# A change to a kernel

A Trainium2 kernel in raw Bass. Each change is traced through the code before it is run; then its result is given, and at the end why.

## The inputs

From the reference program:

~~~python
kernel_name = 'mk_adj_ffn_d1_adj_r2_300630'
_drawn_inputs = setup_inputs
def setup_inputs(seed: int=0):
    np.random.seed(seed)
    _w = jnp.asarray
    def _rec_inputs():
        import jax
        import jax.numpy as jnp
        _gk = jax.random.key(seed)
        x = -0.0002928 + 1 * jax.random.normal(jax.random.fold_in(_gk, 1), (64, 128, 128), jnp.float32)
        _a = jax.random.bernoulli(jax.random.fold_in(_gk, 2), 0.0625, (64, 128, 128))
        adj = _a.astype(jnp.int32)
        return (x, adj)
    x, adj = _rec_inputs()
    def _L0_gnn_setup():
        import jax, jax.numpy as jnp
        import numpy as np
        NEG_INF = -9000000000000000.0
        ALPHA = 0.2
        key = jax.random.key(seed)
        k1, k2, k3, k4 = jax.random.split(key, 4)
        B, N, Fin, Fout = (8, 1024, 128, 128)
        h = jax.random.normal(k1, (B, N, Fin), dtype=jnp.float32)
        adj = jax.random.randint(k2, (B, N, N), 0, 2, dtype=jnp.int32)
        W = jax.random.normal(k3, (Fin, Fout), dtype=jnp.float32) * 0.05
        a = jax.random.normal(k4, (2 * Fout, 1), dtype=jnp.float32) * 0.05
        return {'h': h, 'adj': adj, 'W': W, 'a': a}
    _L0_gnn_all = _L0_gnn_setup()
    _L0_gnn_in = {k: v for k, v in _L0_gnn_all.items() if k in ('W', 'a')}
    del _L0_gnn_all
    def _L0_ffn_setup():
        import jax, jax.numpy as jnp
        import numpy as np
        B, T, D, H, E = (16, 2048, 128, 256, 8)
        key = jax.random.key(seed)
        ks = jax.random.split(key, 5)
        x = jax.random.normal(ks[0], (B, T, D), dtype=jnp.float32)
        gate_w = jax.random.normal(ks[1], (D, E), dtype=jnp.float32) * 0.02
        gate_b = jnp.zeros((E,), dtype=jnp.float32)
        W1 = jax.random.normal(ks[2], (E, D, H), dtype=jnp.float32) * 0.02
        b1 = jnp.zeros((E, H), dtype=jnp.float32)
        W2 = jax.random.normal(ks[3], (E, H, D), dtype=jnp.float32) * 0.02
        b2 = jnp.zeros((E, D), dtype=jnp.float32)
        return {'x': x, 'gate_w': gate_w, 'gate_b': gate_b, 'W1': W1, 'b1': b1, 'W2': W2, 'b2': b2}
    _L0_ffn_all = _L0_ffn_setup()
    _L0_ffn_in = {k: v for k, v in _L0_ffn_all.items() if k in ('gate_w', 'gate_b', 'W1', 'b1', 'W2', 'b2')}
    del _L0_ffn_all
    return {'x': x, 'adj': adj, 'L0_gnn_W': _L0_gnn_in['W'], 'L0_gnn_a': _L0_gnn_in['a'], 'L0_ffn_gate_w': _L0_ffn_in['gate_w'], 'L0_ffn_gate_b': _L0_ffn_in['gate_b'], 'L0_ffn_W1': _L0_ffn_in['W1'], 'L0_ffn_b1': _L0_ffn_in['b1'], 'L0_ffn_W2': _L0_ffn_in['W2'], 'L0_ffn_b2': _L0_ffn_in['b2']}
def setup_inputs(seed=0):
    import zlib
    import numpy as np
    out = dict(_drawn_inputs(seed))
    spreads = {'L0_ffn_gate_b': (0.0, 0.49), 'L0_ffn_b1': (0.0, 0.8), 'L0_ffn_b2': (0.0, 0.365)}
    factors = {'L0_ffn_gate_w': 2.783, 'L0_ffn_W1': 6.515, 'L0_ffn_W2': 5.918}
    for name, (base, spread) in spreads.items():
        noise = np.random.default_rng([zlib.crc32(name.encode()), seed]).standard_normal(out[name].shape)
        drawn = base * np.exp(spread * noise) if base else spread * noise
        out[name] = jnp.asarray(drawn.astype(out[name].dtype))
    for name, factor in factors.items():
        out[name] = (out[name] * factor).astype(out[name].dtype)
    return out
~~~

## The kernel

This version passes the check below. Parts that the changes do not touch are left out, as marked.

~~~python
from contextlib import ExitStack
import concourse.bass as bass
from concourse import mybir
F32 = mybir.dt.float32
F32R = mybir.dt.float32r
BF16 = mybir.dt.bfloat16
I32 = mybir.dt.int32
ALU = mybir.AluOpType
ACT = mybir.ActivationFunctionType
AX_X = mybir.AxisListType.X
P = 128
GB = 8
E = 8
HC = 2
NC = E * (E - 1) // 2
REGION = 64 * P
NT = 64
NU = 2 * NT + NC - 1
LATE = NC
UP = 160
AHEAD = 6
WORDS = UP // 2
WE = P + 8 + 2 + 8
WK = P + 8 + 2
SHIFT, RSTD, CW, TOK = P, P + 1, P + 2, P + 2 + E
ROW = TOK + 1
B1 = HC * P
W2C = B1 + HC
B2C = W2C + HC * P
WCOLS = B2C + P
XR = 24
WR = 8
HR = 4
XN = 4
ABSENT = -1000.0
XA = 4
XS = 6
TF = 128
FIELD = TF * E
WORD_MAX = ((E - 1) * TF + NT) * FIELD + NT * E + E - 1
HALF_MASK = -(2.0 ** 52)
SLOPE = 0.2
XB = 5
WB = 3
BOUNDED = "a word of the table holds two tiles (0 to 64) and two experts (0 to 7), a field each"
EPS = 1e-5
def build(nc, x, adj, W, a, gate_w, gate_b, W1, b1, W2, b2, out, sorted_rows):
    NG = x.shape[0] // GB
    N_GRAPHS = x.shape[0]
    x_v = x.rearrange("(i g) n d -> i n g d", g=GB)
    adj_v = adj.rearrange("(i g) n m -> i n g m", g=GB)
    out_v = out.rearrange("g n d -> (g n) d")
    with ExitStack() as ctx:
        def sb(name, shape, dt=F32):
            return ctx.enter_context(nc.sbuf_tensor(name, shape, dt))
        def sem(name):
            return ctx.enter_context(nc.semaphore(name))
        wh_ps = ctx.enter_context(nc.psum_tensor("wh_ps", [P, 3, 512], F32))
        at_ps = ctx.enter_context(nc.psum_tensor("at_ps", [P, 3, 512], F32))
        q_ps = ctx.enter_context(nc.psum_tensor("q_ps", [P, 1024], F32))
        ident = sb("ident", [P, P])
        mask_diag = sb("mask_diag", [P, P], BF16)
        mask_rows = sb("mask_rows", [32, P], BF16)
        ones_bf = sb("ones_bf", [P, 512], BF16)
        earlier = sb("earlier", [P, P], BF16)
        selector_raw = sb("selector_raw", [32, 2 * GB, P])
# ... lines 67 to 99 left out
        unit_w = sb("unit_w", [P, WR, W2C])
        unit_x = sb("unit_x", [P, XS, P])
        xnT = sb("xnT", [P, NT + 1, P])
        xin = xnT[:, 1:1 + XB * GB, :].rearrange("n (b g) d -> n b g d", g=GB)
        adj_sb = sb("adj_sb", [P, 2, GB * P], I32)
        mask = sb("mask", [P, 2, GB * P], BF16)
        bn = sb("bn", [P, 2 * GB, 6])
# ... lines 107 to 111 left out
        rstd_start = sb("rstd_start", [P, 4, GB])
        xT = sb("xT", [P, GB, P])
        wh = sb("wh", [P, WB, GB, WK + 1])
        x_gate = sb("x_gate", [P, N_GRAPHS, E])
        s_cols = sb("s_cols", [P, 2, 2, GB], F32R)
        s_rows = sb("s_rows", [32, P], F32R)
        scores = sb("scores", [P, GB * P])
        lrelu = sb("lrelu", [P, GB * P])
        less_max = sb("less_max", [P, GB])
        probs = sb("probs", [P, GB, P])
        probsT = sb("probsT", [P, GB, P])
        rowinv = sb("rowinv", [P, GB])
        rows = sb("rows", [P, N_GRAPHS + 1, ROW])
        logits = sb("logits", [P, N_GRAPHS, E])
        r_exp = sb("r_exp", [P, GB, E])
        key = sb("key", [P, GB, E])
        top = sb("top", [P, GB, E])
        key2 = sb("key2", [P, GB, E])
        top2 = sb("top2", [P, GB, E])
        weight = sb("weight", [P, GB, E])
        small = sb("small", [P, 16, GB])
        chosen = sb("chosen", [P, GB + 1, NC], BF16)
        rank = sb("rank", [P, 2, GB + 1, NC])
        slot = sb("slot", [P, GB, NC])
        pos_f = sb("pos_f", [P, GB])
        pos = sb("pos", [P, N_GRAPHS], I32)
        count = sb("count", [P, NC])
        cum = sb("cum", [P, 2, NC])
        before = sb("before", [P, NC])
        skip = sb("skip", [P, NC])
        passed = sb("passed", [P, 16, NC])
        row_f = sb("row_f", [P, 16])
        row_of = sb("row_of", [P, NT], I32)
        bounds = sb("bounds", [P, 2])
        until = sb("until", [P, NC])
# ... lines 147 to 157 left out
        hid = sb("hid", [P, HR, HC, P])
# ... lines 159 to 198 left out
        rows_sorted = sem("rows_sorted")
# ... lines 200 to 207 left out
        xnT_ready = sem("xnT_ready")
        unit_ready = sem("unit_ready")
        up_done = sem("up_done")
        hid_ready = sem("hid_ready")
        down_done = sem("down_done")
        o_added = sem("o_added")
        o_stored = sem("o_stored")
        LS = 4
        LN = 4
        RT = 20
        PL = 3
        def bank(ps, g):
            return ps[:, g // 3, :], g % 3
        def expert_in(word, k):
            return within(word >> 17 if k == 0 else word & (E - 1), E - 1)
        def tile_in(word, k):
            return within((word >> (10 if k == 0 else 3)) & (TF - 1), NT)
        def within(value, most):
            return nc.s_assert_within(value, 0, most, skip_runtime_bounds_check_because=BOUNDED)
        block = ctx.enter_context(nc.Block())
        @block.sync
        def _(sp):
            def load_x(g):
                if g >= XB:
                    sp.wait_ge(x1_ready, g - XB + 1)
                sp.dma_start(xin[:, g % XB, :, :], x_v[g]).then_inc(x_loaded[g % XB], 16)
            def load_adj(g):
                if g >= 2:
                    sp.wait_ge(mask_ready, g - 1)
                sp.dma_start(adj_sb[:, g % 2, :].rearrange("n (g m) -> n g m", g=GB), adj_v[g])\
                    .then_inc(adj_loaded[g % 2], 16)
            load_x(0)
            sp.dma_start(w_raw[:, :], W).then_inc(gnn_loaded, 16)
            sp.dma_start(gate_raw[:, :], gate_w).then_inc(gnn_loaded, 16)
            sp.dma_start(gate_a[:, E:E + 1], a[0:P, :]).then_inc(gnn_loaded, 16)
            sp.dma_start(gate_a[:, E + 1:E + 2], a[P:2 * P, :]).then_inc(gnn_loaded, 16)
            sp.dma_start(b1_rows[:, :], b1.rearrange("e (c p) -> (e c) p", c=HC)).then_inc(gnn_loaded, 16)
            load_adj(0)
            load_x(1)
            load_adj(1)
            load_x(2)
            sp.dma_start(gb_row[:, :], gate_b.rearrange("(o e) -> o e", o=1).broadcast_to([P, E])).then_inc(gb_loaded, 16)
            sp.dma_start(experts[:, :, 0:B1], W1.rearrange("e d h -> d e h")).then_inc(experts_loaded, 16)
            w2_v = W2.rearrange("e (c p) d -> c p e d", c=HC)
            for c in range(HC):
                sp.dma_start(experts[:, :, W2C + c * P:W2C + (c + 1) * P], w2_v[c]).then_inc(experts_loaded, 16)
            b2_v = b2.rearrange("(o e) d -> o e d", o=1)
            sp.wait_ge(filled, 2)
            for k in range(3):
                sp.dma_start(b2_raw[32 * k:32 * k + 1, :, :], b2_v).then_inc(b2_loaded, 16)
            load_x(3)
            load_x(4)
            for g in range(2, NG):
                load_adj(g)
                if g + 3 < NG:
                    load_x(g + 3)
            sp.wait_ge(o_stored, 16 * NT)
        @block.gpsimd
        def _(pool):
            def rstd_of_start(g):
                pool.wait_ge(start_step, LS * g + LS)
                nc.gpsimd.tensor_tensor(rstd_start[:, g, :], stat_start[:, 4, :], minus_half[:, 0:GB], ALU.pow)\
                    .then_inc(rstd_start_ready, 1)
# ... lines 271 to 291 left out
            nc.gpsimd.iota(region_i[:, :], pattern=[[REGION, NC]], base=0, channel_multiplier=0)
            nc.gpsimd.iota(rows[:, 1:N_GRAPHS + 1, TOK].bitcast(I32), pattern=[[P, N_GRAPHS]], base=0, channel_multiplier=1)
            nc.gpsimd.iota(part_i[:, :], pattern=[[0, 1]], base=0, channel_multiplier=1)
            nc.gpsimd.iota(slot_i[:, :], pattern=[[P, NT]], base=0, channel_multiplier=1)
            nc.gpsimd.iota(unit_i[:, :], pattern=[[1, UP]], base=int(ABSENT), channel_multiplier=0)
            for hi in range(2, E + 1):
                n = hi - 1
                at = n * (hi - 2) // 2
                rising = hi % 2 == 1
                nc.gpsimd.memset(pair[:, 0, at:at + n], float(E - hi))
                nc.gpsimd.iota(class_i[:, at:at + n], pattern=[[1 if rising else -1, n]],
                               base=at if rising else at + n - 1, channel_multiplier=0)
                nc.gpsimd.iota(first_i[:, at:at + n], pattern=[[-1 if rising else 1, n]],
                               base=E - 1 if rising else E - n, channel_multiplier=0).then_inc(consts, 1)
            pool.wait_ge(consts, 13)
            nc.gpsimd.tensor_copy(place[:, :], place_i[:, :])
            nc.gpsimd.tensor_copy(class_no[:, :], class_i[:, :])
            nc.gpsimd.tensor_copy(region[:, :], region_i[:, :])
            nc.gpsimd.tensor_copy(pair[:, 1, :], first_i[:, :])
            nc.gpsimd.tensor_copy(part[:, :], part_i[:, :]).then_inc(consts, 1)
            def sort_rows(first, last):
                for t in range(first, last):
                    nc.gpsimd.indirect_dma_start(
                        out=sorted_rows, out_offset=bass.IndirectOffsetOnAxis(ap=pos[:, t:t + 1], axis=0),
                        in_=rows[:, t + 1, :], in_offset=None).then_inc(rows_sorted, 16)
            def rstd_of(i):
                w = GB if i + 4 >= NG else 2 * GB
                pool.wait_ge(ln_step, LN * i + LN)
                if i >= 2:
                    pool.wait_ge(wh_ready, min(i + 3, NG))
                nc.gpsimd.tensor_tensor(rstd[:, i % 2, 0:w], stat[:, 5, 0:w], minus_half[:, 0:w], ALU.pow)\
                    .then_inc(rstd_ready, 1)
            for g in range(1, 4):
                rstd_of_start(g)
            for i in range(NG):
                if i >= 2:
                    pool.wait_ge(place_step, PL * (i - 1))
                    sort_rows((i - 2) * GB, (i - 2) * GB + 4)
                rstd_of(i)
                if i >= 2:
                    sort_rows((i - 2) * GB + 4, (i - 1) * GB)
            for i in range(NG - 2, NG):
                pool.wait_ge(place_step, PL * (i + 1))
                sort_rows(i * GB, (i + 1) * GB)
            def load_tile(q):
                if q % 16 == 0:
                    pool.wait_ge(rows_known, q // 16 + 1)
                if q >= XR:
                    pool.wait_ge(xn_ready, q - XR + 1)
                nc.gpsimd.indirect_dma_start(
                    out=rows[:, q + 1, :].bitcast(I32), out_offset=None, in_=sorted_rows.bitcast(I32),
                    in_offset=bass.IndirectOffsetOnAxis(ap=row_of[:, q:q + 1], axis=0)).then_inc(tile_loaded[q % XR], 16)
            def store_tile(q):
                pool.wait_ge(o_added, min(2 * q + LATE + 1, NU))
                nc.gpsimd.indirect_dma_start(
                    out=out_v, out_offset=bass.IndirectOffsetOnAxis(ap=rows[:, q + 1, TOK:TOK + 1].bitcast(I32), axis=0),
                    in_=rows[:, q + 1, 0:P], in_offset=None).then_inc(o_stored, 16)
            pool.wait_ge(rows_sorted, 16 * N_GRAPHS)
            first_store = 22
            stored = 0
            for q in range(NT):
                load_tile(q)
                if q >= first_store and (q - first_store) % 2 == 1:
                    store_tile(stored)
                    stored += 1
            for q in range(stored, NT):
                store_tile(q)
        @block.scalar
        def _(act):
            def make_mask(g):
                act.wait_ge(adj_loaded[g % 2], 16 * (g // 2) + 16)
                if g >= 2:
                    act.wait_ge(scores_done, 2 * (g - 1))
                nc.scalar.activation(mask[:, g % 2, :], adj_sb[:, g % 2, :], ACT.Sign, bias=half_col[:, :], scale=-1.0)\
                    .then_inc(mask_ready, 1)
            def copy_xT(g, h):
                act.wait_ge(xT_done, 2 * g + h + 1)
                if g >= 1:
                    act.wait_ge(wh_done, g)
                nc.scalar.activation(xT[:, 4 * h:4 * h + 4, :].rearrange("d g n -> d (g n)"), q_ps[:, h * 512:(h + 1) * 512],
                                     ACT.Copy).then_inc(xT_ready, 1)
            def copy_wh(g):
                act.wait_ge(wh_done, g + 1)
                if g < 4:
                    act.wait_ge(rstd_start_ready, g + 1)
                    by = rstd_start[:, g, :]
                else:
                    act.wait_ge(rstd_ready, g - 3)
                    by = rstd[:, g % 2, GB:2 * GB]
                if g >= WB:
                    act.wait_ge(attn_done, 3 * (g - WB + 1))
                if g == 0:
                    act.wait_ge(consts, 14)
                for k in range(GB):
                    src, o = bank(wh_ps, k)
# ... lines 387 to 392 left out
            def copy_s(g):
                act.wait_ge(s_done, g + 1)
                if g >= 1:
                    act.wait_ge(scores_done, 2 * g)
                nc.scalar.activation(s_rows[:, :], q_ps[0:32, 0:P], ACT.Copy).then_inc(s_ready, 1)
            def copy_scores(g, h):
                act.wait_ge(scores_done, 2 * g + h + 1)
                if g >= 1:
                    act.wait_ge(lrelu_ready, 2 * (g - 1) + h + 1)
                nc.scalar.activation(scores[:, h * 512:(h + 1) * 512], q_ps[:, h * 512:(h + 1) * 512], ACT.Copy)\
                    .then_inc(scores_copied, 1)
            def exp(g):
                if g >= 1:
                    act.wait_ge(probsT_done, 2 * g)
                for k in range(GB):
                    if k % 4 == 0:
                        act.wait_ge(max_ready, 2 * g + 1 + k // 4)
                    last = nc.scalar.activation(probs[:, k, :], lrelu[:, k * P:(k + 1) * P], ACT.Exp,
                                                bias=less_max[:, k:k + 1])
                    if k % 4 == 3:
                        last.then_inc(exp_ready, 1)
            def copy_probsT(g, h):
                act.wait_ge(probsT_done, 2 * g + h + 1)
                if g >= 1 and h == 0:
                    act.wait_ge(attn_done, 3 * g)
                nc.scalar.activation(probsT[:, 4 * h:4 * h + 4, :].rearrange("m g n -> m (g n)"),
                                     q_ps[:, h * 512:(h + 1) * 512], ACT.Copy).then_inc(probsT_ready, 1)
            def exp_router(g):
                act.wait_ge(router_step, RT * g + 5)
                nc.scalar.activation(r_exp[:, :, :], logits[:, g * GB:(g + 1) * GB, :], ACT.Exp).then_inc(router_exp, 1)
            def copy_rank(g):
                act.wait_ge(rank_done, g + 1)
                if g >= 2:
                    act.wait_ge(place_step, PL * (g - 1))
                nc.scalar.activation(rank[:, g % 2, :, :].rearrange("n g c -> n (g c)"), q_ps[:, 0:(GB + 1) * NC], ACT.Copy)\
                    .then_inc(rank_ready, 1)
            act.wait_ge(setup_pe, 2)
            nc.scalar.activation(w_ext[:, 0:P], wh_ps[:, 0, 0:P], ACT.Copy)
            nc.scalar.activation(wT[:, :], wh_ps[:, 0, P:2 * P], ACT.Copy)
            nc.scalar.activation(w_ext[:, WK:WE], wh_ps[:, 0, 2 * P:2 * P + E], ACT.Copy)
            nc.scalar.activation(gate_a[:, 0:E], wh_ps[:, 0, 2 * P:2 * P + E], ACT.Copy).then_inc(setup_act, 1)
            act.wait_ge(setup_pe, 3)
            nc.scalar.activation(w_ext[:, P:WK], wh_ps[:, 1, 0:E + 2], ACT.Copy).then_inc(setup_act, 1)
            nc.scalar.activation(experts[:, :, B1:B1 + HC],
                                 wh_ps[:, 1, 16:16 + E * HC].rearrange("p (e c) -> p e c", e=E), ACT.Copy)\
# ... lines 438 to 467 left out
                    copy_rank(i - 2)
                if i >= 1:
                    exp_router(i - 1)
                if i + 3 < NG:
                    copy_xT(i + 3, 0)
                    copy_xT(i + 3, 1)
                if i + 2 < NG:
                    make_mask(i + 2)
            copy_rank(NG - 2)
            exp_router(NG - 1)
            copy_rank(NG - 1)
            def gelu(n):
                act.wait_ge(up_done, n + 1)
                if n >= HR:
                    act.wait_ge(down_done, n - HR + 1)
                for c in range(HC):
                    last = nc.scalar.activation(hid[:, n % HR, c, :], wh_ps[:, n % 3, c * P:(c + 1) * P], ACT.Gelu,
                                                bias=unit_w[:, n % WR, B1 + c:B1 + c + 1])
                last.then_inc(hid_ready, 1)
            def normalise(q):
                act.wait_ge(tile_loaded[q % XR], 16 * (q // XR) + 16)
                if q >= XN:
                    act.wait_ge(xnT_done, q - XN + 1)
                t = rows[:, q + 1, :]
                nc.scalar.activation(xn[:, q % XN, :], t[:, 0:P], ACT.Identity, bias=t[:, SHIFT:SHIFT + 1],
                                     scale=t[:, RSTD:RSTD + 1]).then_inc(xn_ready, 1)
            def copy_xnT(q):
                act.wait_ge(xnT_done, q + 1)
                nc.scalar.activation(xnT[:, q + 1, :], q_ps[:, (q % 2) * 512:(q % 2) * 512 + P], ACT.Copy)\
                    .then_inc(xnT_ready, 1)
            for q in range(5):
                normalise(q)
                if q >= 2:
                    copy_xnT(q - 2)
            for n in range(NU):
                gelu(n)
                if n % 2 == 0:
                    if n // 2 + 3 < NT:
                        copy_xnT(n // 2 + 3)
                    if n // 2 + 5 < NT:
                        normalise(n // 2 + 5)
        @block.vector
        def _(dve):
            def stats_at_start(g):
                dve.wait_ge(x_loaded[g], 16)
                for k in range(GB):
                    last = nc.vector.bn_stats(bn_start[:, g, k, :], xin[:, g, k, :])
                last.then_inc(start_step, 1)
                if g >= 1:
                    dve.wait_ge(rstd_start_ready, g)
# ... lines 518 to 529 left out
            def split_s(g):
                dve.wait_ge(wh_ready, g + 1)
                if g >= 1:
                    dve.wait_ge(s_done, g)
                cols = wh[:, g % WB, :, P + E:P + E + 2].rearrange("n g w -> n w g")
                nc.vector.tensor_copy(s_cols[:, 0, :, :], cols).then_inc(split_step, 1)
                dve.wait_ge(split_step, 2 * g + 1)
                nc.vector.tensor_tensor(s_cols[:, 1, :, :], cols, s_cols[:, 0, :, :].bitcast(F32), ALU.subtract)\
                    .then_inc(split_step, 1)
            def leaky(g, h):
                cols = slice(h * 512, (h + 1) * 512)
                dve.wait_ge(scores_copied, 2 * g + h + 1)
                if g >= 1:
                    dve.wait_ge(exp_ready, 2 * (g - 1) + h + 1)
                nc.vector.scalar_tensor_tensor(out=lrelu[:, cols], in0=scores[:, cols], scalar=SLOPE, in1=scores[:, cols],
                                               op0=ALU.mult, op1=ALU.max).then_inc(lrelu_ready, 1)
            def row_max(g, h):
                dve.wait_ge(lrelu_ready, 2 * g + h + 1)
                nc.vector.tensor_reduce(less_max[:, 4 * h:4 * h + 4],
                                        lrelu[:, h * 512:(h + 1) * 512].rearrange("n (g m) -> n g m", g=4), AX_X, ALU.max,
                                        negate=True).then_inc(max_ready, 1)
            def softmax_shift(g):
                leaky(g, 0)
                leaky(g, 1)
                row_max(g, 0)
                row_max(g, 1)
            def row_sums(g, b):
                n = 3 if b < 2 else 2
                dve.wait_ge(attn_done, 3 * g + b + 1)
                nc.vector.reciprocal(rowinv[:, 3 * b:3 * b + n],
                                     at_ps[:, b, 0:n * (WK + 1)].rearrange("n (k c) -> n k c", k=n)[:, :, WK])\
                    .then_inc(rowinv_ready, 1)
            def x1(g, k):
                if k % 3 == 0:
                    dve.wait_ge(rowinv_ready, 3 * g + k // 3 + 1)
                src, o = bank(at_ps, k)
                last = nc.vector.scalar_tensor_tensor(
                    out=rows[:, 1 + g * GB + k, 0:P], in0=src[:, o * (WK + 1):o * (WK + 1) + P],
                    scalar=rowinv[:, k:k + 1], in1=xin[:, g % XB, k, :], op0=ALU.mult, op1=ALU.add)
                if k == GB - 1:
                    last.then_inc(x1_ready, 1)
            def gates(g):
                first = g * GB
                nc.vector.tensor_tensor(logits[:, first:first + 6, :].rearrange("n (b k) e -> n b k e", b=2),
                                        at_ps[:, 0:2, 0:3 * (WK + 1)].rearrange("n b (k c) -> n b k c", k=3)[:, :, :, P:P + E],
                                        rowinv[:, 0:6].rearrange("n (b k) -> n b k", b=2)[:, :, :, None]
                                        .broadcast_to([P, 2, 3, E]), ALU.mult)
                nc.vector.tensor_tensor(logits[:, first + 6:first + 8, :],
                                        at_ps[:, 2, 0:2 * (WK + 1)].rearrange("n (k c) -> n k c", k=2)[:, :, P:P + E],
                                        rowinv[:, 6:8, None].broadcast_to([P, 2, E]), ALU.mult).then_inc(logits_ready, 1)
            def of_x1(i, k):
                if k == 0:
                    dve.wait_ge(x1_ready, i + 1)
                last = nc.vector.bn_stats(bn[:, k, :], rows[:, 1 + i * GB + k, 0:P])
                if k == GB - 1 and i + 4 >= NG:
                    last.then_inc(ln_step, 1)
            def of_x(i, k):
                g = i + 4
                if k == 0:
                    dve.wait_ge(x_loaded[g % XB], 16 * (g // XB) + 16)
                last = nc.vector.bn_stats(bn[:, GB + k, :], xin[:, g % XB, k, :])
                if k == GB - 1:
                    last.then_inc(ln_step, 1)
            def norms(i):
                w = GB if i + 4 >= NG else 2 * GB
# ... lines 595 to 612 left out
            def over_e(t):
                return t[:, :, None].broadcast_to([P, GB, E])
            def of(t, g):
                return t[:, g * GB:(g + 1) * GB]
            def step(g, n):
                dve.wait_ge(router_step, RT * g + n)
            def gate_sum(g):
                dve.wait_ge(rstd_ready, g + 1)
                dve.wait_ge(logits_ready, g + 1)
                by = rstd[:, g % 2, 0:GB]
                nc.vector.tensor_tensor(rows[:, 1 + g * GB:1 + (g + 1) * GB, SHIFT:RSTD + 1], minus_mean[:, :, :],
                                        by[:, :, None].broadcast_to([P, GB, 2]), ALU.mult)
                nc.vector.tensor_tensor(of(logits, g), of(logits, g), of(x_gate, g), ALU.add).then_inc(router_step, 1)
            def gate_scale(g):
                step(g, 1)
                nc.vector.tensor_tensor(of(logits, g), of(logits, g), over_e(rstd[:, g % 2, 0:GB]), ALU.mult)\
                    .then_inc(router_step, 1)
            def gate_bias(g):
                step(g, 2)
                nc.vector.tensor_tensor(of(logits, g), of(logits, g), gb_row[:, None, :].broadcast_to([P, GB, E]), ALU.add)\
                    .then_inc(router_step, 1)
            def gate_max(g):
                step(g, 3)
                nc.vector.tensor_reduce(m1, of(logits, g), AX_X, ALU.max).then_inc(router_step, 1)
            def gate_shift(g):
                step(g, 4)
                nc.vector.tensor_tensor(of(logits, g), of(logits, g), over_e(m1), ALU.subtract).then_inc(router_step, 1)
            def first_keys(g):
                step(g, 5)
                nc.vector.scalar_tensor_tensor(out=kk, in0=of(logits, g), scalar=0.0, in1=places, op0=ALU.is_ge, op1=ALU.mult)\
                    .then_inc(router_step, 1)
            def first_place(g):
                step(g, 6)
                nc.vector.tensor_reduce(k1, kk, AX_X, ALU.max).then_inc(router_step, 1)
            def first_is(g):
                step(g, 7)
                nc.vector.tensor_tensor(tt, places, over_e(k1), ALU.is_equal).then_inc(router_step, 1)
            def exp_total(g):
                dve.wait_ge(router_exp, g + 1)
                nc.vector.tensor_reduce(total, ex, AX_X, ALU.add).then_inc(router_step, 1)
            def others(g):
                step(g, 9)
                nc.vector.scalar_tensor_tensor(out=kk, in0=tt, scalar=-2.0, in1=ex, op0=ALU.mult, op1=ALU.add)
                nc.vector.reciprocal(p1, total).then_inc(router_step, 1)
            def second_max(g):
                step(g, 10)
                nc.vector.tensor_reduce(e2, kk, AX_X, ALU.max).then_inc(router_step, 1)
            def second_is(g):
                step(g, 11)
                nc.vector.tensor_tensor(kk2, kk, over_e(e2), ALU.is_ge).then_inc(router_step, 1)
            def second_keys(g):
                step(g, 12)
                nc.vector.tensor_tensor(kk2, kk2, places, ALU.mult)
                nc.vector.tensor_tensor(ww, ex, over_e(p1), ALU.mult).then_inc(router_step, 1)
            def second_place(g):
                step(g, 13)
                nc.vector.tensor_reduce(k2, kk2, AX_X, ALU.max).then_inc(router_step, 1)
            def pair_order(g):
                step(g, 14)
                nc.vector.tensor_tensor(hi, k1, k2, ALU.max)
                nc.vector.tensor_tensor(lo, k1, k2, ALU.min)
                nc.vector.tensor_tensor(tt2, places, over_e(k2), ALU.is_equal).then_inc(router_step, 1)
            def pair_sides(g):
                step(g, 15)
                nc.vector.scalar_tensor_tensor(out=tri, in0=hi, scalar=-3.0, in1=hi, op0=ALU.add, op1=ALU.mult)
                nc.vector.tensor_tensor(tt2, tt2, tt, ALU.add).then_inc(router_step, 1)
            def pair_class(g):
                step(g, 16)
                nc.vector.scalar_tensor_tensor(out=cls, in0=tri, scalar=0.5, in1=lo, op0=ALU.mult, op1=ALU.add)\
                    .then_inc(router_step, 1)
                nc.vector.tensor_tensor(rows[:, 1 + g * GB:1 + (g + 1) * GB, CW:CW + E], tt2, ww, ALU.mult)\
                    .then_inc(router_step, 1)
            def pair_chosen(g):
                step(g, 18)
                nc.vector.tensor_tensor(chosen[:, 0:GB, :], class_no[:, None, :].broadcast_to([P, GB, NC]),
                                        cls[:, :, None].broadcast_to([P, GB, NC]), ALU.is_equal).then_inc(router_step, 2)
            def slots(g):
                dve.wait_ge(rank_ready, g + 1)
                nc.vector.tensor_tensor(slot[:, :, :], rank[:, g % 2, 0:GB, :], chosen[:, 0:GB, :], ALU.mult)\
                    .then_inc(place_step, 1)
            def sum_slots(g):
                dve.wait_ge(place_step, PL * g + 1)
                nc.vector.tensor_reduce(pos_f[:, :], slot[:, :, :], AX_X, ALU.add).then_inc(place_step, 1)
            def store_slots(g):
                dve.wait_ge(place_step, PL * g + 2)
                nc.vector.tensor_copy(pos[:, g * GB:(g + 1) * GB], pos_f[:, :]).then_inc(place_step, 1)
# ... lines 699 to 764 left out
            dve.wait_ge(consts, 2)
            nc.vector.tensor_scalar(centre[:, :], ident[:, :], -1.0 / P, None, ALU.add).then_inc(centre_ready, 1)
            stats_at_start(0)
            dve.wait_ge(consts, 14)
# ... lines 769 to 838 left out
            def table_wait(n):
                dve.wait_ge(table_step, n)
# ... lines 841 to 866 left out
            def find_rows(c):
# ... lines 868 to 870 left out
                nc.vector.tensor_tensor(passed[:, :, :], at[:, :, None].broadcast_to([P, 16, NC]),
                                        after[:, None, :].broadcast_to([P, 16, NC]), ALU.is_ge).then_inc(table_step, 1)
                table_wait(3 * c + 8)
                nc.vector.tensor_tensor(passed[:, :, :], passed[:, :, :], skip[:, None, :].broadcast_to([P, 16, NC]),
# ... lines 875 to 877 left out
                table_wait(3 * c + 10)
                nc.vector.tensor_tensor(row_of[:, 16 * c:16 * c + 16], at, row_f[:, :], ALU.add).then_inc(rows_known, 1)
            for c in range(4):
                find_rows(c)
# ... lines 882 to 895 left out
            table_wait(24)
            with nc.allow_low_precision("a count of experts, 8 at most"):
                nc.vector.tensor_reduce(used_total[:, :], used[:, :], AX_X, ALU.add).then_inc(table_step, 1)
            nc.vector.tensor_tensor(used_before[:, :, :], lower[:, :, :], used[:, None, :].broadcast_to([P, E, E]), ALU.mult)\
                .then_inc(table_step, 1)
            table_wait(26)
# ... lines 902 to 906 left out
            dve.wait_ge(starts_done, 1)
            nc.vector.tensor_tensor(unit_at[:, :], place_in[:, :], wh_ps[:, 2, 0:1].broadcast_to([P, E]), ALU.add)\
                .then_inc(table_step, 1)
            table_wait(29)
            nc.vector.tensor_tensor(units[:, :, :], unit_no[:, None, :].broadcast_to([P, E, UP]),
                                    unit_at[:, :, None].broadcast_to([P, E, UP]), ALU.is_equal).then_inc(table_step, 1)
            dve.wait_ge(table_done, 1)
            nc.vector.tensor_copy(odd_units[0:1, :], wh_ps[0:1, 1, 0:WORDS]).then_inc(table_step, 1)
            table_wait(31)
            nc.vector.scalar_tensor_tensor(out=table[0:1, :], in0=wh_ps[0:1, 0, 0:WORDS], scalar=float(FIELD),
                                           in1=odd_units[0:1, :], op0=ALU.mult, op1=ALU.add).then_inc(table_ready, 1)
            rows_flat = rows[:, :, :].rearrange("n t w -> n (t w)")
            def copy_weights(n, e):
                nc.vector.tensor_copy(unit_w[:, n % WR, :], experts[:, bass.ds(e, 1), 0:W2C]).then_inc(unit_ready, 1)
            def load_word(j):
                return nc.values_load(table[0:1, j:j + 1], engines=[mybir.EngineType.DVE], min_val=0, max_val=WORD_MAX,
                                      skip_runtime_bounds_check_because=BOUNDED)
            def copy_x(n, word):
                tile = tile_in(word, n % 2)
                dve.wait_ge(xnT_ready, min(n // 2 + 1, NT))
                nc.vector.tensor_copy(unit_x[:, n % XS, :], xnT[:, bass.ds(tile, 1), :]).then_inc(unit_ready, 1)
            def combine(n, word):
                tile = tile_in(word, n % 2)
                e = expert_in(word, n % 2)
                dve.wait_ge(down_done, n + 1)
                if n >= 1:
                    dve.wait_ge(o_added, n)
                o = rows[:, bass.ds(tile, 1), 0:P].rearrange("n o d -> n (o d)")
                nc.vector.scalar_tensor_tensor(out=o, in0=at_ps[:, n % 3, 0:P], scalar=rows_flat[:, bass.ds(tile * ROW + e + CW, 1)],
                                               in1=o, op0=ALU.mult, op1=ALU.add).then_inc(o_added, 1)
            dve.wait_ge(table_ready, 1)
            dve.wait_ge(setup_act, 3)
            dve.wait_ge(experts_loaded, 48)
            words = [load_word(j) for j in range(AHEAD // 2 + 1)]
            for n in range(AHEAD):
                copy_weights(n, expert_in(words[n // 2], n % 2))
            for n in range(XA):
                copy_x(n, words[n // 2])
            for j in range((NU + 1) // 2):
                n = 2 * j
                if n + AHEAD < NU:
                    copy_weights(n + AHEAD, expert_in(words[j + AHEAD // 2], 0))
                if n + XA < NU:
                    copy_x(n + XA, words[j + XA // 2])
                combine(n, words[j])
                if n + 1 + AHEAD < NU:
                    copy_weights(n + 1 + AHEAD, expert_in(words[j + AHEAD // 2], 1))
                if n + 2 + AHEAD < NU:
                    words.append(load_word(j + 1 + AHEAD // 2))
                if n + 1 + XA < NU:
                    copy_x(n + 1 + XA, words[j + XA // 2])
                if n + 1 < NU:
                    combine(n + 1, words[j])
        @block.tensor
        def _(pe):
            def keep_busy(count):
                for _ in range(count):
                    nc.tensor.matmul(q_ps[:, 0:512], ones_bf[:, 0:P], ones_bf[:, :], start=True, stop=True)
            pe.wait_ge(filled, 1)
            keep_busy(10)
            pe.wait_ge(centre_ready, 1)
            pe.wait_ge(gnn_loaded, 80)
            nc.tensor.matmul(wh_ps[:, 0, 0:P], centre[:, :], w_raw[:, :], start=True, stop=True)
            nc.tensor.matmul(wh_ps[:, 0, P:2 * P], w_raw[:, :], centre[:, :], start=True, stop=True).then_inc(setup_pe, 1)
            nc.tensor.matmul(wh_ps[:, 0, 2 * P:2 * P + E], centre[:, :], gate_raw[:, :], start=True, stop=True)\
                .then_inc(setup_pe, 1)
            nc.tensor.transpose(wh_ps[:, 1, 16:16 + E * HC], b1_rows[:, :], ident[0:E * HC, 0:E * HC])
            pe.wait_ge(setup_act, 1)
            nc.tensor.matmul(wh_ps[:, 1, 0:E + 2], wT[:, :], gate_a[:, :], start=True, stop=True).then_inc(setup_pe, 1)
            def turn_x(g):
                pe.wait_ge(x_loaded[g % XB], 16 * (g // XB) + 16)
                for h in range(2):
# ... lines 979 to 988 left out
                    for k in range(4 * h, 4 * h + 4):
                        last = nc.tensor.transpose(q_ps[:, k * P:(k + 1) * P], xin[:, g % XB, k, :], ident[:, :])
                    last.then_inc(xT_done, 1)
            def project(g):
                if g >= 1:
                    pe.wait_ge(wh_ready, g)
                else:
                    pe.wait_ge(setup_act, 3)
                for k in range(GB):
                    if k % 4 == 0:
                        pe.wait_ge(xT_ready, 2 * g + 1 + k // 4)
                    dst, o = bank(wh_ps, k)
                    last = nc.tensor.matmul(dst[:, o * WE:(o + 1) * WE], xT[:, k, :], w_ext[:, :], start=True, stop=True)
                last.then_inc(wh_done, 1)
            def score(g):
                pe.wait_ge(split_step, 2 * g + 2)
# ... lines 1005 to 1019 left out
                for h in range(2):
# ... lines 1021 to 1025 left out
                    for k in range(h * 4, (h + 1) * 4):
                        last = nc.tensor.matmul(q_ps[:, k * P:(k + 1) * P], selector[:, GB + k, :], s_rows[:, :],
                                                start=False, stop=(k % 4 == 3))
                    last.then_inc(scores_done, 1)
            def attend(g):
                for h in range(2):
# ... lines 1032 to 1034 left out
                    else:
                        pe.wait_ge(scores_copied, 2 * min(g + 1, NG - 1) + 1 + h)
                    for k in range(4 * h, 4 * h + 4):
                        last = nc.tensor.transpose(q_ps[:, k * P:(k + 1) * P], probs[:, k, :], ident[:, :])
                    last.then_inc(probsT_done, 1)
                if g >= 1:
                    pe.wait_ge(logits_ready, g)
                for h in range(2):
                    pe.wait_ge(probsT_ready, 2 * g + 1 + h)
                    for k in range(4 * h, 4 * h + 4):
# ... lines 1045 to 1047 left out
                        if k in (2, 5, 7):
                            last.then_inc(attn_done, 1)
            def count_ranks(g):
                pe.wait_ge(router_step, RT * (g + 1))
# ... lines 1052 to 1084 left out
            pe.wait_ge(table_step, 25)
            nc.tensor.matmul(wh_ps[:, 2, 0:1], earlier[:, :], used_total[:, :], start=True, stop=True).then_inc(starts_done, 1)
            pe.wait_ge(table_step, 30)
            for odd in range(2):
                for e in range(E):
                    nc.tensor.matmul(wh_ps[0:1, odd, 0:WORDS], value_cols[:, odd, E:E + 1], units[:, e, odd:UP:2], start=(e == 0),
                                     stop=False)
                for e in range(1, E):
                    last = nc.tensor.matmul(wh_ps[0:1, odd, 0:WORDS], value_cols[:, odd, e:e + 1], units[:, e, odd:UP:2],
                                            start=False, stop=(e == E - 1))
            last.then_inc(table_done, 1)
            experts_bf = experts[:, :, :].bitcast(BF16)
            def turn(q):
                pe.wait_ge(xn_ready, q + 1)
                if q >= 2:
                    pe.wait_ge(xnT_ready, q - 1)
                nc.tensor.transpose(q_ps[:, (q % 2) * 512:(q % 2) * 512 + P], xn[:, q % XN, :], ident[:, :]).then_inc(xnT_done, 1)
            def unit_copies(n):
                if n < XA:
                    return AHEAD + n + 1
                return n + 1 + min(n - XA + 1 + AHEAD, NU)
            def up(n):
                pe.wait_ge(unit_ready, unit_copies(n))
                if n >= 3:
                    pe.wait_ge(hid_ready, n - 2)
                for c in range(HC):
                    last = nc.tensor.matmul(wh_ps[:, n % 3, c * P:(c + 1) * P], unit_w[:, n % WR, c * P:(c + 1) * P],
                                            unit_x[:, n % XS, :], start=True, stop=True)
                last.then_inc(up_done, 1)
            def load_word(j):
                return nc.values_load(table[0:1, j:j + 1], engines=[mybir.EngineType.PE], min_val=0, max_val=WORD_MAX,
                                      skip_runtime_bounds_check_because=BOUNDED)
            def down(n, word):
                e = expert_in(word, n % 2)
                pe.wait_ge(hid_ready, n + 1)
                if n == 0:
                    pe.wait_ge(b2_step, 6)
                    pe.wait_ge(experts_loaded, 48)
                if n >= 3:
                    pe.wait_ge(o_added, n - 2)
                b2_rows = experts_bf[0:65, bass.ds(e, 1), 2 * B2C + 1:2 * WCOLS:2]
                nc.tensor.matmul(at_ps[:, n % 3, 0:P], ones_bf[0:65, 0:P], b2_rows, start=True, stop=False)
                for c in range(HC):
                    last = nc.tensor.matmul(at_ps[:, n % 3, 0:P], hid[:, n % HR, c, :],
                                            experts[:, bass.ds(e, 1), W2C + c * P:W2C + (c + 1) * P],
                                            start=False, stop=(c == HC - 1))
                last.then_inc(down_done, 1)
            for q in range(3):
                turn(q)
            pe.wait_ge(table_ready, 1)
            words = [load_word(j) for j in range(2)]
            up(0)
            up(1)
            for j in range((NU + 1) // 2):
                n = 2 * j
                if j + 3 < NT:
                    turn(j + 3)
                if n + 2 < NU:
                    up(n + 2)
                down(n, words[j])
                if n + 3 < NU:
                    up(n + 3)
                if n + 4 < NU:
                    words.append(load_word(j + 2))
                if n + 1 < NU:
                    down(n + 1, words[j])
_INS = ["x", "adj", "L0_gnn_W", "L0_gnn_a", "L0_ffn_gate_w", "L0_ffn_gate_b", "L0_ffn_W1", "L0_ffn_b1", "L0_ffn_W2",
        "L0_ffn_b2"]
def kernel(**inputs):
    import numpy as np
    import concourse.bacc as bacc
    from concourse.bass_utils import run_bass_kernel_spmd
    nc = bacc.Bacc("TRN2", target_bir_lowering=False, num_devices=1)
    arrays, args = {}, []
    for name in _INS:
        v = np.ascontiguousarray(inputs[name])
        arrays[f"in_{name}"] = v
        args.append(nc.dram_tensor(f"in_{name}", v.shape, mybir.dt.from_np(v.dtype), kind="ExternalInput").ap())
    out = nc.dram_tensor("out_x", inputs["x"].shape, F32, kind="ExternalOutput").ap()
    sorted_rows = nc.dram_tensor("sorted_rows", (NC * REGION, ROW), F32, kind="Internal").ap()
    build(nc, *args, out, sorted_rows)
    r = run_bass_kernel_spmd(nc, [arrays], core_ids=[0])
    return r.results[0]["out_x"]
~~~

## The check

Each version is built for the chip and then run in the instruction-level simulator with its race detector on. The run must end, and the outputs must be finite and agree with the reference within bounds. A version can fail by a data race, a semaphore race, a deadlock, NaN or inf, wrong values, a read of memory that it has not written, or a refusal by the build. The simulator fills memory that was never written with NaN and refuses most reads of bytes that still belong to an earlier tile.

## Change 1, to the kernel above

~~~diff
--- before.py
+++ after.py
@@ -24,6 +24,7 @@
 WK = P + 8 + 2
 SHIFT, RSTD, CW, TOK = P, P + 1, P + 2, P + 2 + E
 ROW = TOK + 1
+ROW_STEP = 144
 B1 = HC * P
 W2C = B1 + HC
 B2C = W2C + HC * P
@@ -37,6 +38,7 @@
 XS = 6
 TF = 128
 FIELD = TF * E
+PR = 6
 WORD_MAX = ((E - 1) * TF + NT) * FIELD + NT * E + E - 1
 HALF_MASK = -(2.0 ** 52)
 SLOPE = 0.2
@@ -121,7 +123,7 @@
         probs = sb("probs", [P, GB, P])
         probsT = sb("probsT", [P, GB, P])
         rowinv = sb("rowinv", [P, GB])
-        rows = sb("rows", [P, N_GRAPHS + 1, ROW])
+        rows = sb("rows", [P, N_GRAPHS + 1, ROW_STEP])
         logits = sb("logits", [P, N_GRAPHS, E])
         r_exp = sb("r_exp", [P, GB, E])
         key = sb("key", [P, GB, E])
@@ -220,8 +222,13 @@
             return ps[:, g // 3, :], g % 3
         def expert_in(word, k):
             return within(word >> 17 if k == 0 else word & (E - 1), E - 1)
-        def tile_in(word, k):
-            return within((word >> (10 if k == 0 else 3)) & (TF - 1), NT)
+        def tile_times(word, k, size):
+            if k == 0:
+                return within((word & ((TF - 1) * FIELD)) // 64 * (size * 64 // FIELD), NT * size)
+            return within((word & ((TF - 1) * E)) * (size // E), NT * size)
+        def of_unit(ps, n, width):
+            half = n // 3 % 2
+            return ps[:, n % 3, half * width:(half + 1) * width]
         def within(value, most):
             return nc.s_assert_within(value, 0, most, skip_runtime_bounds_check_because=BOUNDED)
         block = ctx.enter_context(nc.Block())
@@ -313,7 +320,7 @@
                 for t in range(first, last):
                     nc.gpsimd.indirect_dma_start(
                         out=sorted_rows, out_offset=bass.IndirectOffsetOnAxis(ap=pos[:, t:t + 1], axis=0),
-                        in_=rows[:, t + 1, :], in_offset=None).then_inc(rows_sorted, 16)
+                        in_=rows[:, t + 1, 0:ROW], in_offset=None).then_inc(rows_sorted, 16)
             def rstd_of(i):
                 w = GB if i + 4 >= NG else 2 * GB
                 pool.wait_ge(ln_step, LN * i + LN)
@@ -339,7 +346,7 @@
                 if q >= XR:
                     pool.wait_ge(xn_ready, q - XR + 1)
                 nc.gpsimd.indirect_dma_start(
-                    out=rows[:, q + 1, :].bitcast(I32), out_offset=None, in_=sorted_rows.bitcast(I32),
+                    out=rows[:, q + 1, 0:ROW].bitcast(I32), out_offset=None, in_=sorted_rows.bitcast(I32),
                     in_offset=bass.IndirectOffsetOnAxis(ap=row_of[:, q:q + 1], axis=0)).then_inc(tile_loaded[q % XR], 16)
             def store_tile(q):
                 pool.wait_ge(o_added, min(2 * q + LATE + 1, NU))
@@ -481,7 +488,7 @@
                 if n >= HR:
                     act.wait_ge(down_done, n - HR + 1)
                 for c in range(HC):
-                    last = nc.scalar.activation(hid[:, n % HR, c, :], wh_ps[:, n % 3, c * P:(c + 1) * P], ACT.Gelu,
+                    last = nc.scalar.activation(hid[:, n % HR, c, :], of_unit(wh_ps, n, HC * P)[:, c * P:(c + 1) * P], ACT.Gelu,
                                                 bias=unit_w[:, n % WR, B1 + c:B1 + c + 1])
                 last.then_inc(hid_ready, 1)
             def normalise(q):
@@ -501,7 +508,7 @@
                     copy_xnT(q - 2)
             for n in range(NU):
                 gelu(n)
-                if n % 2 == 0:
+                if n % 2 == 1:
                     if n // 2 + 3 < NT:
                         copy_xnT(n // 2 + 3)
                     if n // 2 + 5 < NT:
@@ -916,23 +923,24 @@
             nc.vector.scalar_tensor_tensor(out=table[0:1, :], in0=wh_ps[0:1, 0, 0:WORDS], scalar=float(FIELD),
                                            in1=odd_units[0:1, :], op0=ALU.mult, op1=ALU.add).then_inc(table_ready, 1)
             rows_flat = rows[:, :, :].rearrange("n t w -> n (t w)")
+            xnT_flat = xnT[:, :, :].rearrange("n t w -> n (t w)")
             def copy_weights(n, e):
                 nc.vector.tensor_copy(unit_w[:, n % WR, :], experts[:, bass.ds(e, 1), 0:W2C]).then_inc(unit_ready, 1)
             def load_word(j):
                 return nc.values_load(table[0:1, j:j + 1], engines=[mybir.EngineType.DVE], min_val=0, max_val=WORD_MAX,
                                       skip_runtime_bounds_check_because=BOUNDED)
             def copy_x(n, word):
-                tile = tile_in(word, n % 2)
+                at = tile_times(word, n % 2, P)
                 dve.wait_ge(xnT_ready, min(n // 2 + 1, NT))
-                nc.vector.tensor_copy(unit_x[:, n % XS, :], xnT[:, bass.ds(tile, 1), :]).then_inc(unit_ready, 1)
+                nc.vector.tensor_copy(unit_x[:, n % XS, :], xnT_flat[:, bass.ds(at, P)]).then_inc(unit_ready, 1)
             def combine(n, word):
-                tile = tile_in(word, n % 2)
+                at = tile_times(word, n % 2, ROW_STEP)
                 e = expert_in(word, n % 2)
                 dve.wait_ge(down_done, n + 1)
                 if n >= 1:
                     dve.wait_ge(o_added, n)
-                o = rows[:, bass.ds(tile, 1), 0:P].rearrange("n o d -> n (o d)")
-                nc.vector.scalar_tensor_tensor(out=o, in0=at_ps[:, n % 3, 0:P], scalar=rows_flat[:, bass.ds(tile * ROW + e + CW, 1)],
+                o = rows_flat[:, bass.ds(at, P)]
+                nc.vector.scalar_tensor_tensor(out=o, in0=of_unit(at_ps, n, P), scalar=rows_flat[:, bass.ds(at + e + CW, 1)],
                                                in1=o, op0=ALU.mult, op1=ALU.add).then_inc(o_added, 1)
             dve.wait_ge(table_ready, 1)
             dve.wait_ge(setup_act, 3)
@@ -944,19 +952,16 @@
                 copy_x(n, words[n // 2])
             for j in range((NU + 1) // 2):
                 n = 2 * j
-                if n + AHEAD < NU:
-                    copy_weights(n + AHEAD, expert_in(words[j + AHEAD // 2], 0))
-                if n + XA < NU:
-                    copy_x(n + XA, words[j + XA // 2])
-                combine(n, words[j])
-                if n + 1 + AHEAD < NU:
-                    copy_weights(n + 1 + AHEAD, expert_in(words[j + AHEAD // 2], 1))
+                for k in range(2):
+                    if n + k + AHEAD < NU:
+                        copy_weights(n + k + AHEAD, expert_in(words[j + AHEAD // 2], k))
+                    if n + k + XA < NU:
+                        copy_x(n + k + XA, words[j + XA // 2])
                 if n + 2 + AHEAD < NU:
                     words.append(load_word(j + 1 + AHEAD // 2))
-                if n + 1 + XA < NU:
-                    copy_x(n + 1 + XA, words[j + XA // 2])
-                if n + 1 < NU:
-                    combine(n + 1, words[j])
+                for k in range(2):
+                    if n + k < NU:
+                        combine(n + k, words[j])
         @block.tensor
         def _(pe):
             def keep_busy(count):
@@ -1105,10 +1110,10 @@
                 return n + 1 + min(n - XA + 1 + AHEAD, NU)
             def up(n):
                 pe.wait_ge(unit_ready, unit_copies(n))
-                if n >= 3:
-                    pe.wait_ge(hid_ready, n - 2)
+                if n >= PR:
+                    pe.wait_ge(hid_ready, n - PR + 1)
                 for c in range(HC):
-                    last = nc.tensor.matmul(wh_ps[:, n % 3, c * P:(c + 1) * P], unit_w[:, n % WR, c * P:(c + 1) * P],
+                    last = nc.tensor.matmul(of_unit(wh_ps, n, HC * P)[:, c * P:(c + 1) * P], unit_w[:, n % WR, c * P:(c + 1) * P],
                                             unit_x[:, n % XS, :], start=True, stop=True)
                 last.then_inc(up_done, 1)
             def load_word(j):
@@ -1120,12 +1125,12 @@
                 if n == 0:
                     pe.wait_ge(b2_step, 6)
                     pe.wait_ge(experts_loaded, 48)
-                if n >= 3:
-                    pe.wait_ge(o_added, n - 2)
+                if n >= PR:
+                    pe.wait_ge(o_added, n - PR + 1)
                 b2_rows = experts_bf[0:65, bass.ds(e, 1), 2 * B2C + 1:2 * WCOLS:2]
-                nc.tensor.matmul(at_ps[:, n % 3, 0:P], ones_bf[0:65, 0:P], b2_rows, start=True, stop=False)
+                nc.tensor.matmul(of_unit(at_ps, n, P), ones_bf[0:65, 0:P], b2_rows, start=True, stop=False)
                 for c in range(HC):
-                    last = nc.tensor.matmul(at_ps[:, n % 3, 0:P], hid[:, n % HR, c, :],
+                    last = nc.tensor.matmul(of_unit(at_ps, n, P), hid[:, n % HR, c, :],
                                             experts[:, bass.ds(e, 1), W2C + c * P:W2C + (c + 1) * P],
                                             start=False, stop=(c == HC - 1))
                 last.then_inc(down_done, 1)
@@ -1139,15 +1144,14 @@
                 n = 2 * j
                 if j + 3 < NT:
                     turn(j + 3)
-                if n + 2 < NU:
-                    up(n + 2)
-                down(n, words[j])
-                if n + 3 < NU:
-                    up(n + 3)
+                for k in range(2, 4):
+                    if n + k < NU:
+                        up(n + k)
                 if n + 4 < NU:
                     words.append(load_word(j + 2))
-                if n + 1 < NU:
-                    down(n + 1, words[j])
+                for k in range(2):
+                    if n + k < NU:
+                        down(n + k, words[j])
 _INS = ["x", "adj", "L0_gnn_W", "L0_gnn_a", "L0_ffn_gate_w", "L0_ffn_gate_b", "L0_ffn_W1", "L0_ffn_b1", "L0_ffn_W2",
         "L0_ffn_b2"]
 def kernel(**inputs):
~~~

### Trace

1. The hunks, in order.
 - `ROW_STEP = 144` and `PR = 6` are new; `rows` becomes [P, 65, 144] and `ROW` stays 139.
 - `tile_in` becomes `tile_times`, a tile number already multiplied by a size.
 - `of_unit` splits each bank of `wh_ps` and `at_ps` into two halves chosen by `n // 3 % 2`.
 - `sort_rows` and `load_tile` slice `rows` to `0:ROW`.
 - `gelu` reads `of_unit(wh_ps, ...)`; `copy_xnT` and `normalise` follow odd units instead of even ones.
 - `copy_x` and `combine` use flat views with `bass.ds(at, P)`.
 - The DVE loop issues two weight copies and two x copies, then two combines.
 - `up` waits `hid_ready` for n - 5 from n = 6; `down` waits `o_added` for n - 5 from n = 6.
 - The PE loop issues `up(2j+2)`, `up(2j+3)`, `down(2j)`, `down(2j+1)`.

2. Address arithmetic. For k = 0 the field is tile*1024; `// 64` gives tile*16; the factor is 128*64//1024 = 8 or 144*64//1024 = 9, so tile*128 or tile*144. For k = 1 the field is tile*8, and 128//8 = 16 or 144//8 = 18 give the same products. WORD_MAX is 960*1024 + 519 = 983559. The largest slice of `rows_flat` ends at 9216 + 128 = 9344 of 9360, and the largest weight index is 9216 + 7 + 130 = 9353, inside. For `xnT_flat`, 8192 + 128 = 8320 is exactly its width.

3. Does a reader of `rows` still assume a pitch of 139? `rows_flat` is taken from the widened tensor and its scalar index uses `ROW_STEP`. The two indirect DMAs move 139 words on each side, and `sorted_rows` keeps `ROW`. The five padding words of a row are never read by the printed lines. Growth is 65*5*4 = 1300 bytes per partition; a total cannot be formed from the printed allocations.

4. Does `unit_copies` match the new DVE order? NU = 128 + 28 - 1 = 155. The prologue makes 6 + 4 = 10 copies. Trip 0 makes w6 (11), x4 (12), w7 (13), x5 (14). `up(4)` waits 5 + min(7, 155) = 12 and `up(5)` waits 6 + 8 = 14. Near the end, x151 is copied at j = 73 after w153: 154 + 152 = 306, and `up(151)` waits 152 + 154 = 306. x152 is copied after w154: 155 + 153 = 308, and the wait is 153 + 155 = 308. The counts agree.

5. Are `unit_w` and `unit_x` slots free when overwritten? In trip j, w(2j+6) and w(2j+7) take the slots of units 2j-2 and 2j-1; x(2j+4) and x(2j+5) take those of the same units. The preceding `combine(2j-1)` waited `down_done` 2j, which stands behind `hid_ready` 2j and so behind `up` and `gelu` of both units. `dve.wait_ge(down_done, n + 1)` closes this.

6. Can the new order deadlock? DVE trip j needs `xnT_ready` j+3, that is `copy_xnT(j+2)`, issued after `gelu(2j-1)`. That gelu needs x(2j-1), copied in DVE trip j-3. PE `turn(j+3)` needs `normalise(j+3)` and `copy_xnT(j+1)`, both after `gelu(2j-3)`, whose `up` was issued in trip j-3. `up(2j+3)` needs x from DVE trip j-1, behind `combine(2j-3)`, whose `down` belongs to PE trip j-2. `store_tile(0)` at q = 23 waits `o_added` 29; combine(28) needs normalised tiles up to about 19, loaded already. The last `copy_xnT(63)` follows `gelu(121)`. No cycle appears.

7. Word lists. DVE starts with four words and trip j appends word j+4, used as `words[j+4]` in trip j+1. PE starts with two and trip j appends word j+2 before trip j+1 uses j+1. Both lists suffice.

8. Does a `start=True` in one half harm the other half? It clears the bank's bits, not data. Each `up` matmul stands alone, and each `down` group of three matmuls is consecutive on PE, so no open group loses its bits. Values hold.

9. Is PE kept off a bank that ScalarE is reading? `wh_ps` is [P, 3, 512] F32, so each n % 3 is one full 2 KiB bank. Units 0 and 3 both use bank 0: columns 0:256 and 256:512. PE issues `up(0)`, `up(1)`, then in trip 0 `turn(3)`, `up(2)`, `up(3)`, before `down(0)`. The old `up(3)` waited `hid_ready` 1. The new `if n >= PR` skips that wait for n = 3. The remaining wait is `unit_ready` 10, all from the DVE prologue. `turn(3)` waits `xn_ready` 4 and `xnT_ready` 2, which ACT reaches before `gelu(0)`. Nothing therefore orders `up(3)` writing bank 0 with `gelu(0)` reading bank 0.

10. Does a middle trip recover that order? For even n = 2j+2, `down(2j-1)` is earlier on PE and has waited `hid_ready` 2j, so `gelu(n-3)` is done. For odd n = 2j+3, `gelu(2j)` is the reader in the same bank, and `down(2j)`, which waits for it, comes afterwards. At j = 10, `up(23)` waits `hid_ready` 18 and `unit_ready` 50; the latter stands behind `combine(17)`. The preceding `down(19)` proves `hid_ready` 20, so gelu(19) only. `gelu(20)` may be reading bank 2 while `up(23)` writes bank 2.

11. And `at_ps`? `down(20)` waits `o_added` 15, and through x20 (DVE trip 8, after `combine(15)`) it knows 16 combines. `combine(17)` reads bank 2 half 1, while `down(20)` writes bank 2 half 0. Nothing printed makes `down(20)` wait for `o_added` 18, as the old n - 2 did. The bytes differ; the bank and all four quadrants are the same.

12. Do disjoint halves excuse it? The Trainium skill's page "PSUM — Partial Sum Buffer" says that a TensorE write together with a ScalarE or VectorE access to the same bank and quadrant collides even at disjoint columns, raises an error and can return wrong data; the guard must be by bank and quadrant. Here both parties span all 128 partitions.

13. The left-out lines (find_rows, norms, score and the others) precede this phase and do not add a wait inside the printed `up`, `down`, `gelu` or `combine`. Addresses, counts, ring reuse and progress hold. The removed bank-level waits leave `up(3)` against `gelu(0)` as the first unordered pair, repeated on odd units, with `down` against `combine` beside it. The missing order exists on every schedule, though actual overlap depends on timing. The forecast is a PSUM bank conflict.

Verdict before the run: it fails with a data race (chance of passing: 27 in 100).

### Result

The version failed with a data race.

~~~text
PsumBankConflict: PSUM bank conflict (core 0): Activation READ(wh_ps) and the earlier PE WRITE(wh_ps) both use PSUM bank 0, partitions 0-31, and nothing orders them: the earlier instruction is PE instruction #530 and engine Activation is only synchronized with PE instructions through #523.
Prior Instruction I-9944 :  PE Matmult out=[dt.float32@wh_ps_set+384:[[1536, 128], [1, 128]]] in=[dt.float32@unit_x_set+384:[[768, 128], [1, 128]], dt.float32@unit_w_set+902:[[2064, 128], [1, 128]]] start_tensor_calc=True stop_tensor_calc=True tile_size=(128, 128) tile_position=(0, 0)  update:S[up_done]++1
Current Instruction I-1299 : ACT Activation wait:S[up_done]>=1 out=[dt.float32@hid_set:[[1024, 128], [1, 128]]] in=[dt.float32@wh_ps_set:[[1536, 128], [1, 128]], dt.float32@unit_w_set+256:[[2064, 128], [1, 1]], 1, 0] func=ActivationFunctionType.Gelu 
~~~

## Trying a fix

Steps 9 to 12 found this. PE instruction #530 writes `wh_ps_set+384`, unit 3's half of bank 0. The message's Activation is `gelu(0)`, waiting only `up_done` 1 and synchronised through #523. `PR = 6` drops the bank wait in `up` and `down`; restoring reuse distance 3 mends both.

~~~diff
--- before.py
+++ after.py
@@ -39,5 +39,5 @@
 TF = 128
 FIELD = TF * E
-PR = 6
+PR = 3
 WORD_MAX = ((E - 1) * TF + NT) * FIELD + NT * E + E - 1
 HALF_MASK = -(2.0 ** 52)
~~~

`up(n)` again waits `hid_ready` n - 2, so `gelu(n-3)` has left the bank; `down(n)` waits `o_added` n - 2 for `combine(n-3)`. The new risk is a deadlock with the paired loops. `up(2j+3)` needs `gelu(2j)`, whose `up` is a trip earlier, and `down(2j+1)` needs `combine(2j-2)`, whose `down` is too, so no cycle appears. The halves, pitch and loop order stay. A hidden later fault remains possible but looks unlikely. Chance of passing: 89 in 100.

The patched version passed the check.

The patched version passed, so the waits at distance three suffice for the check; it was not run on a chip. The patch cures the fault for `wh_ps` and `at_ps` alike, though no run tested either wait alone. It gives up reuse at distance six, so the halves of `of_unit` add no depth, while the pitch, address arithmetic and regrouped loops stay. Restoring `n - 2` in the two waits, and `n >= 3` as their condition, would give the same order.

## Why change 1 failed

The rule that decides the case is the one on the page "PSUM — Partial Sum Buffer" and in the message alike: two engines are kept apart by bank and quadrant, whatever the columns. Before the change `pe.wait_ge(hid_ready, n - 2)` and, for `at_ps`, `pe.wait_ge(o_added, n - 2)` held that order. On a chip the page gives error 1004 and mostly wrong reads when the accesses overlap, so harm depends on timing.

The trace in hindsight. The forecast was right, by the true cause; step 9 decided it and named the very pair.

Step 11 is false in its example: "Nothing printed makes `down(20)` wait for `o_added` 18". PE issues `up(23)` before `down(20)`; its `unit_ready` 50 is the copy of x23 in DVE trip 9, behind `combine(17)` on a strict FIFO, as step 10 itself had noted. So 18 combines are known, not 16. The second fault is real in the failing version on odd units: `down(3)` against `combine(0)`, or `down(21)` against `combine(18)`, both bank 0. The failing run stopped before reaching it. The patched version has the wait that orders both pairs.

Step 1 is inexact for `at_ps`: with a width of `P`, `of_unit` uses columns 0:128 and 128:256 of a bank of 512, not two halves of the bank. Nothing in the case turns on it.

The failing run settles that the check does not excuse disjoint halves of a bank. The run that passed bears out step 6 on progress, with the stricter waits at distance three in place.

To carry over. When a PSUM ring is deepened by splitting banks into halves, keep accesses by any two of TensorE, ScalarE and VectorE, reads and writes alike, ordered by bank and quadrant, and trace which unit in the other half is still in use, including order carried by earlier waits on the same queue.
